# A change to a kernel

A Trainium2 kernel in Tile for eight cores. Each change is traced through the code before it is run; then its result is given, and at the end why.

## The inputs

From the reference program:

~~~python
kernel_name = 'mk_flamingo_gated_d1_seqx_r8_f94d82'
~~~

The reference program's inputs, by name, type and shape, before any split over the cores:

~~~text
x: bfloat16 [64, 128, 128]
ctx_1024: bfloat16 [64, 77, 128]
g_xattn: bfloat16 [1]
g_ffn: bfloat16 [1]
L0_xattn_Wk: bfloat16 [128, 128]
L0_xattn_Wq: bfloat16 [128, 128]
L0_xattn_Wv: bfloat16 [128, 128]
L0_ffn_sim_matrix: bfloat16 [128, 16]
L0_ffn_gates: bfloat16 [16]
L0_ffn_q_proj: bfloat16 [16, 128, 128]
L0_ffn_k_proj: bfloat16 [16, 128, 128]
L0_ffn_v_proj: bfloat16 [16, 128, 128]
L0_ffn_o_proj: bfloat16 [16, 128, 128]
~~~

## The kernel

This version passes the check below.

~~~python
import concourse.bass as bass
from concourse import mybir
from contextlib import ExitStack
from concourse.masks import make_identity
from concourse.libnrt import PhysicalAddress, logical_to_physical_core_id
from concourse.replica_groups import get_dma_mask_from_physical
BF = mybir.dt.bfloat16
F32 = mybir.dt.float32
ALU = mybir.AluOpType
ACTF = mybir.ActivationFunctionType
AX = mybir.AxisListType
ET = mybir.EngineType
NB = 8
C = 128
E = 16
EP = 8
CTX = 77
EPS = 1e-5
LN2 = 0.6931471805599453
RS = 1.0 / (128.0 ** 0.5)
GROUPS = [[0], [1, 2], [3, 4], [5, 6], [7]]
NG = len(GROUPS)
VIA_PE = (0, 1)
def input_shard_spec():
    ax = ("core_a", "core_b", "hbm")
    return {"x": (ax, None, None), "ctx_1024": (ax, None, None)}
def kernel(tc, ins, outs):
    nc = tc.nc
    out = outs[0]
    x, ctx = ins["x"], ins["ctx_1024"]
    V_, A_, P_ = nc.vector, nc.scalar, nc.gpsimd
    with ExitStack() as es:
        cp = es.enter_context(tc.sbuf_pool(name="const", bufs=1))
        sb = es.enter_context(tc.sbuf_pool(name="work", bufs=3))
        keep = es.enter_context(tc.sbuf_pool(name="keep", bufs=1))
        dr = es.enter_context(tc.tile_pool(name="dram", bufs=1, space=bass.MemoryType.DRAM))
        psm = es.enter_context(tc.psum_pool(name="psm", bufs=5))
        pbg = es.enter_context(tc.psum_pool(name="pbg", bufs=1))
        def small(shape, dt, name):
            return psm.tile(shape, dt, name=name, tag="sm")
        def const(shape, dt, name):
            return cp.tile(shape, dt, name=name)
        recv = [keep.tile([128, 8, len(gr) * C], BF, name=f"recv{p}") for p, gr in enumerate(GROUPS)]
        cc = es.enter_context(tc.collective(replica_groups=[list(range(8))], shared_outs=[r[:] for r in recv], sems=NG))
        xs0 = const([128, 1, C], BF, "xs0")
        xs1 = const([128, NB - 1, C], BF, "xs1")
        cx0 = const([CTX, 1, C], BF, "cx0")
        cx1 = const([CTX, NB - 1, C], BF, "cx1")
        wq = const([128, 128], BF, "wq")
        wk = const([128, 128], BF, "wk")
        wv = const([128, 128], BF, "wv")
        sim = const([64, 2, E], BF, "sim")
        gts = const([128, E], BF, "gts")
        gx = const([128, 1], BF, "gx")
        gf = const([128, 1], BF, "gf")
        wts = {n: [const([128, EP // 2, 2, 128], BF, f"W{n}{i}") for i in range(2)] for n in "qkvo"}
        def xs(b):
            return xs0[:, 0, :] if b == 0 else xs1[:, b - 1, :]
        def cx(b):
            return cx0[:, 0, :] if b == 0 else cx1[:, b - 1, :]
        def wt(n_, ep, j):
            return wts[n_][ep // 4][:, ep % 4, j, :]
        ident = const([128, 128], BF, "ident")
        ones = const([64, 64], F32, "ones")
        lb = const([128, 1], F32, "lb")
        lb12 = const([128, 1], F32, "lb12")
        Sel = const([128, 2, 2, 64], BF, "Sel")
        mv1 = const([128, NB, 2], F32, "mv1")
        rs1 = const([128, NB], F32, "rs1")
        xc = [keep.tile([128, C], F32, name=f"xc{b}") for b in range(NB)]
        rq = const([128, 6], F32, "rq")
        rqm = const([128, 2], F32, "rqm")
        wqc = const([128, 128], BF, "wqc")
        AT = const([128, 128], BF, "AT")
        vm6 = const([128, 6], F32, "vm6")
        vm = const([128, 2], F32, "vm")
        wvE = const([128, C + 1], BF, "wvE")
        sn = const([64, 2, E], BF, "sn")
        sg = const([128, E], F32, "sg")
        sq = const([64, 2, E], F32, "sq")
        rn = const([64, E], F32, "rn")
        tgx = const([128, 1], F32, "tgx")
        tgf = const([128, 1], F32, "tgf")
        xT, cT, G, V = {}, {}, {}, {}
        def stats1(lo, hi):
            for b in range(lo, hi):
                st = sb.tile([128, 6], F32, name=f"st1_{b}", tag="st1")
                V_.bn_stats(out=st[:], in_=xs(b))
                V_.bn_aggr(out=mv1[:, b, :], in_=st[:])
                P_.tensor_scalar(out=xc[b][:], in0=xs(b), scalar1=mv1[:, b, 0:1], scalar2=None, op0=ALU.subtract)
        def scale1(lo, hi):
            r = rs1[:, lo:hi]
            V_.tensor_scalar(out=r, in0=mv1[:, lo:hi, 1], scalar1=EPS, scalar2=128.0, op0=ALU.add, op1=ALU.mult)
            A_.activation(out=r, in_=r, func=ACTF.Ln)
            A_.activation(out=r, in_=r, func=ACTF.Exp, scale=-0.5)
        def tr_x(bs, name):
            ps = small([128, len(bs), 128], BF, "psX" + name)
            for i, b in enumerate(bs):
                nc.tensor.transpose(out=ps[:, i, :], in_=xs(b), identity=ident[:])
            t_ = const([128, len(bs), 128], BF, "xT" + name)
            A_.copy(out=t_[:], in_=ps[:])
            for i, b in enumerate(bs):
                xT[b] = t_[:, i, :]
        def tr_ctx(bs, name):
            ps = small([128, len(bs), CTX + 1], BF, "psC" + name)
            for i, b in enumerate(bs):
                nc.tensor.transpose(out=ps[:, i, 0:CTX], in_=cx(b), identity=ident[0:CTX, 0:CTX])
            t_ = const([128, len(bs), CTX], BF, "cT" + name)
            A_.copy(out=t_[:], in_=ps[:, :, 0:CTX])
            for i, b in enumerate(bs):
                cT[b] = t_[:, i, :]
            return t_
        def keys(t_, bs, lo, hi, name):
            n = hi - lo
            g = const([128, n, CTX], BF, "G" + name)
            ps = small([128, n, CTX], F32, f"psG{name}")
            nc.tensor.matmul(ps[:], lhsT=AT[:], rhs=t_[:, lo:hi, :], start=True, stop=True)
            A_.copy(out=g[:], in_=ps[:])
            for i in range(n):
                G[bs[lo + i]] = g[:, i, :]
        def values(bs, name):
            ps = small([CTX, len(bs), C + 1], F32, "psV" + name)
            for i, b in enumerate(bs):
                nc.tensor.matmul(ps[:, i, :], lhsT=cT[b], rhs=wvE[:], start=True, stop=True)
            v = const([CTX, len(bs), C + 1], BF, "V" + name)
            A_.mul(out=v[:], in_=ps[:], mul=tgx[0:CTX, 0:1])
            for i, b in enumerate(bs):
                V[b] = v[:, i, :]
        def tanh_tail(t_):
            V_.tensor_scalar(out=t_[:], in0=t_[:], scalar1=1.0, scalar2=None, op0=ALU.add)
            V_.reciprocal(out=t_[:], in_=t_[:])
            V_.tensor_scalar(out=t_[:], in0=t_[:], scalar1=-2.0, scalar2=1.0, op0=ALU.mult, op1=ALU.add)
        state = [dict() for _ in range(NG)]
        def front(p):
            d = state[p]
            bs = GROUPS[p]
            n = len(bs)
            b0 = bs[0]
            R = range(n)
            psS = small([128, n, CTX], F32, f"psS{p}")
            for i in R:
                nc.tensor.matmul(psS[:, i, :], lhsT=xT[bs[i]], rhs=G[bs[i]], start=True, stop=True)
            yield
            nb = sb.tile([128, n], F32, name=f"nb{p}", tag="nb")
            V_.tensor_reduce(out=nb[:], in_=psS[:], axis=AX.X, op=ALU.max, negate=True)
            V_.tensor_tensor(out=nb[:], in0=nb[:], in1=rs1[:, b0:b0 + n], op=ALU.mult)
            yield
            P = sb.tile([128, n, CTX], BF, name=f"P{p}", tag="P")
            al = sb.tile([128, n], F32, name=f"al{p}", tag="al")
            for i in R:
                A_.activation(out=P[:, i, :], in_=psS[:, i, :], func=ACTF.Exp, scale=rs1[:, b0 + i:b0 + i + 1], bias=nb[:, i:i + 1], accum_out=al[:, i:i + 1])
            yield
            psP = small([CTX, n, 128], BF, f"psP{p}")
            for i in R:
                nc.tensor.transpose(out=psP[:, i, :], in_=P[:, i, :], identity=ident[:])
            V_.reciprocal(out=al[:], in_=al[:])
            yield
            PT = sb.tile([CTX, n, 128], BF, name=f"PT{p}", tag="PT")
            A_.copy(out=PT[:], in_=psP[:])
            yield
            psAt = small([128, n, C + 1], F32, f"psAt{p}")
            for i in R:
                nc.tensor.matmul(psAt[:, i, :], lhsT=PT[:, i, :], rhs=V[bs[i]], start=True, stop=True)
            yield
            x1c = keep.tile([128, n, C], BF, name=f"x1c{p}")
            for i in R:
                V_.scalar_tensor_tensor(out=x1c[:, i, :], in0=psAt[:, i, 0:C], scalar=al[:, i:i + 1], in1=xc[bs[i]][:], op0=ALU.mult, op1=ALU.add)
            yield
            psH = small([128, 2, n, 128], BF, f"psH{p}")
            for i in R:
                for j in range(2):
                    for s in range(2):
                        nc.tensor.transpose(out=psH[64 * s:64 * s + 64, j, i, :], in_=x1c[:, i, :].rearrange("t (r j) -> t j r", j=2)[:, j, :], identity=ident[:], tile_position=(0, 64 * s))
            ssq = sb.tile([128, n], F32, name=f"ssq{p}", tag="ssq")
            junk = sb.tile([128, n, C], BF, name=f"junk{p}", tag="junk")
            for i in R:
                A_.activation(out=junk[:, i, :], in_=x1c[:, i, :], func=ACTF.Square, accum_out=ssq[:, i:i + 1])
            yield
            hT = sb.tile([128, 2, n, 128], BF, name=f"hT{p}", tag="hT")
            V_.tensor_copy(out=hT[:], in_=psH[:])
            yield
            r2 = keep.tile([128, 2, n], F32, name=f"r2{p}")
            V_.tensor_scalar(out=r2[:, 1, :], in0=ssq[:], scalar1=1.0 / C, scalar2=1e-24 / 128.0 * EPS, op0=ALU.mult, op1=ALU.max)
            V_.tensor_scalar(out=r2[:, 0, :], in0=ssq[:], scalar1=1.0 / C, scalar2=EPS, op0=ALU.mult, op1=ALU.add)
            psL = small([128, n, E], F32, f"psL{p}")
            for i in R:
                for j in range(2):
                    nc.tensor.matmul(psL[:, i, :], lhsT=hT[0:64, j, i, :], rhs=sn[:, j, :], start=j == 0, stop=j == 1)
            A_.activation(out=r2[:], in_=r2[:], func=ACTF.Ln, scale=2.0 ** 40)
            A_.activation(out=r2[:], in_=r2[:], func=ACTF.Exp, scale=-0.5, bias=lb[:, 0:1])
            yield
            L = sb.tile([128, n, E], F32, name=f"L{p}", tag="L")
            m8 = sb.tile([128, n, 8], F32, name=f"m8{p}", tag="m8")
            for i in R:
                V_.scalar_tensor_tensor(out=L[:, i, :], in0=psL[:, i, :], scalar=r2[:, 1, i:i + 1], in1=sg[:], op0=ALU.mult, op1=ALU.subtract)
            for i in R:
                V_.max(out=m8[:, i, :], in_=L[:, i, :])
            yield
            mp = sb.tile([128, n], F32, name=f"mp{p}", tag="mp")
            V_.tensor_scalar(out=mp[:], in0=m8[:, :, 0], scalar1=0.0, scalar2=None, op0=ALU.max)
            ex = sb.tile([128, n, E], F32, name=f"ex{p}", tag="ex")
            for i in R:
                V_.tensor_scalar(out=ex[:, i, :], in0=L[:, i, :], scalar1=0.0, scalar2=mp[:, i:i + 1], op0=ALU.max, op1=ALU.subtract)
            A_.activation(out=ex[:], in_=ex[:], func=ACTF.Exp)
            c4 = sb.tile([128, n], F32, name=f"c4{p}", tag="c4")
            V_.tensor_scalar(out=c4[:], in0=m8[:, :, 0], scalar1=0.0, scalar2=4.0, op0=ALU.is_gt, op1=ALU.mult)
            thr = sb.tile([128, n], F32, name=f"th{p}", tag="th")
            for i in R:
                V_.tensor_scalar(out=thr[:, i:i + 1], in0=c4[:, i:i + 1], scalar1=m8[:, i, 1:2], scalar2=1e-37, op0=ALU.add, op1=ALU.min)
            m1 = keep.tile([128, n], F32, name=f"m1_{p}")
            for i in R:
                V_.scalar_tensor_tensor(out=m1[:, i:i + 1], in0=psAt[:, i, C:C + 1], scalar=al[:, i:i + 1], in1=mv1[:, b0 + i, 0:1], op0=ALU.mult, op1=ALU.add)
            yield
            sw = sb.tile([128, n], F32, name=f"sw{p}", tag="sw")
            for i in R:
                V_.scalar_tensor_tensor(out=ex[:, i, :], in0=L[:, i, :], scalar=thr[:, i:i + 1], in1=ex[:, i, :], op0=ALU.is_ge, op1=ALU.mult, accum_out=sw[:, i:i + 1])
            V_.reciprocal(out=sw[:], in_=sw[:])
            yield
            if p in VIA_PE:
                wr = sb.tile([128, n, 8, 2, EP], BF, name=f"wr{p}", tag=f"wr{p}")
            else:
                wr = sb.tile([128, 2, EP, n], BF, name=f"wr{p}", tag="wr")
            for i in R:
                src = ex[:, i, :].rearrange("t (ep s) -> t s ep", s=2)
                dst = wr[:, :, :, i]
                if p in VIA_PE:
                    dst = wr[:, i]
                    src = src.unsqueeze(1).to_broadcast([128, 8, 2, EP])
                V_.tensor_scalar(out=dst, in0=src, scalar1=sw[:, i:i + 1], scalar2=r2[:, 0, i:i + 1], op0=ALU.mult, op1=ALU.mult)
            W = keep.tile([128, EP, n, 128], BF, name=f"W{p}")
            Z = sb.tile([128, EP, 2, n, 128], BF, name=f"Z{p}", tag="Z")
            d.update(W=W, r2=r2, Z=Z)
            def zmul(e0, e1):
                k = e1 - e0
                V_.tensor_tensor(out=Z[:, e0:e1].rearrange("q e j b t -> q e j (b t)"),
                                     in0=W[:, e0:e1].rearrange("q e b t -> q e (b t)").unsqueeze(2).to_broadcast([128, k, 2, n * 128]),
                                     in1=hT[:].rearrange("q j b t -> q j (b t)").unsqueeze(1).to_broadcast([128, k, 2, n * 128]), op=ALU.mult)
            if p in VIA_PE:
                psT = small([128, n, 128], BF, f"psT{p}")
                for i in R:
                    nc.tensor.transpose(out=psT[:, i, :], in_=wr[:, i].rearrange("t d s ep -> t (d s ep)"), identity=ident[:])
                yield
                wT = sb.tile([128, n, 128], BF, name=f"wT{p}", tag="wTp")
                V_.tensor_copy(out=wT[:], in_=psT[:])
                yield
                pw = [small([128, 2, n, 128], F32, f"psB{p}_{g_}") for g_ in range(4)]
                for i in range(2):
                    for g_ in range(4):
                        r_ = slice(32 * g_, 32 * g_ + 32)
                        nc.tensor.matmul(pw[g_][:, i], lhsT=Sel[r_, i], rhs=wT[r_], start=True, stop=True, tile_position=(32 * g_, 0))
                yield
                for g_ in range(4):
                    A_.copy(out=W[:, 2 * g_:2 * g_ + 2], in_=pw[g_][:])
                    zmul(2 * g_, 2 * g_ + 2)
                    yield
            else:
                psT = small([n * E, 128], BF, f"psT{p}")
                nc.tensor.transpose(out=psT[:], in_=wr[:].rearrange("t s ep b -> t (s ep b)"), identity=ident[:])
                yield
                wT = sb.tile([n * E, 128], BF, name=f"wT{p}", tag="wTd")
                V_.tensor_copy(out=wT[:], in_=psT[:])
                wd = dr.tile([n * E, 128], BF, name=f"wd{p}")
                nc.sync.dma_start(out=wd[:], in_=wT[:])
                for s in range(2):
                    nc.sync.dma_start(out=W[64 * s:64 * s + 64].rearrange("q e b t -> q (e b t)"),
                                      in_=wd[8 * n * s:8 * n * (s + 1), :].rearrange("r t -> (r t)").partition_broadcast(64))
                for _ in range(6):
                    yield
                for q in range(0, EP, 2):
                    zmul(q, q + 2)
                    yield
            x1r = keep.tile([128, n, C], F32, name=f"x1r{p}")
            for i in R:
                P_.tensor_scalar(out=x1r[:, i, :], in0=x1c[:, i, :], scalar1=m1[:, i:i + 1], scalar2=None, op0=ALU.add)
            d.update(x1r=x1r)
            yield
        def qkv(p):
            d = state[p]
            n = len(GROUPS[p])
            Z = d["Z"]
            psQK = pbg.tile([128, 2, n, 128], F32, name=f"psQK{p}", tag="qk")
            psV = pbg.tile([128, n, 128], F32, name=f"psVV{p}", tag="v")
            for ep in range(EP):
                for j in range(2):
                    f, l = ep + j == 0, ep == EP - 1 and j == 1
                    nc.tensor.matmul(psQK[:, 0], lhsT=wt("q", ep, j), rhs=Z[:, ep, j], start=f, stop=l, skip_group_check=True)
                    nc.tensor.matmul(psQK[:, 1], lhsT=wt("k", ep, j), rhs=Z[:, ep, j], start=False, stop=l, skip_group_check=True)
                    for i in range(n):
                        nc.tensor.matmul(psV[:, i, :], lhsT=Z[:, ep, j, i, :], rhs=wt("v", ep, j), start=f and i == 0, stop=l, skip_group_check=True)
                if ep < EP - 1:
                    yield
            qk = sb.tile([128, 2, n, 128], BF, name=f"qk{p}", tag="qk")
            v = sb.tile([128, n, 128], BF, name=f"v{p}", tag="vv")
            A_.copy(out=qk[:], in_=psQK[:])
            V_.tensor_copy(out=v[:], in_=psV[:])
            d.update(qk=qk, v=v)
            yield
        def attn(p):
            d = state[p]
            n = len(GROUPS[p])
            R = range(n)
            qk = d["qk"]
            psS = small([128, n, 128], F32, f"psS2{p}")
            for i in R:
                nc.tensor.matmul(psS[:, i, :], lhsT=qk[:, 0, i, :], rhs=qk[:, 1, i, :], start=True, stop=True)
            yield
            mx = sb.tile([128, n], F32, name=f"mx2{p}", tag="mx2")
            V_.tensor_reduce(out=mx[:], in_=psS[:], axis=AX.X, op=ALU.max, negate=True)
            V_.tensor_scalar(out=mx[:], in0=mx[:], scalar1=RS, scalar2=None, op0=ALU.mult)
            P = sb.tile([128, n, 128], BF, name=f"P2{p}", tag="P2")
            al2 = sb.tile([128, n], F32, name=f"al2{p}", tag="al2")
            for i in R:
                A_.activation(out=P[:, i, :], in_=psS[:, i, :], func=ACTF.Exp, scale=RS, bias=mx[:, i:i + 1], accum_out=al2[:, i:i + 1])
            yield
            psP = small([128, n, 128], BF, f"psP2{p}")
            for i in R:
                nc.tensor.transpose(out=psP[:, i, :], in_=P[:, i, :], identity=ident[:])
            PT = sb.tile([128, n, 128], BF, name=f"PT2{p}", tag="PT2")
            A_.copy(out=PT[:], in_=psP[:])
            yield
            psO = small([128, 2, n, 128], F32, f"psO{p}")
            for i in R:
                for j in range(2):
                    for s in range(2):
                        nc.tensor.matmul(psO[64 * s:64 * s + 64, j, i, :], lhsT=d["v"][:, i, :].rearrange("t (r j) -> t j r", j=2)[:, j, :], rhs=PT[:, i, :], start=True, stop=True, tile_position=(0, 64 * s))
            oT = sb.tile([128, 2, n, 128], BF, name=f"oT{p}", tag="oT")
            A_.copy(out=oT[:], in_=psO[:])
            V_.tensor_tensor(out=al2[:], in0=al2[:], in1=d["r2"][:, 0, :], op=ALU.mult)
            V_.reciprocal(out=al2[:], in_=al2[:])
            V_.tensor_scalar(out=al2[:], in0=al2[:], scalar1=tgf[:, 0:1], scalar2=None, op0=ALU.mult)
            yield
            Z2 = sb.tile([128, EP, 2, n, 128], BF, name=f"Z2{p}", tag="Z2")
            d.update(Z2=Z2, al2=al2)
            W = d["W"]
            for e0 in range(0, EP, 2):
                V_.tensor_tensor(out=Z2[:, e0:e0 + 2].rearrange("q e j b t -> q e j (b t)"),
                                 in0=W[:, e0:e0 + 2].rearrange("q e b t -> q e (b t)").unsqueeze(2).to_broadcast([128, 2, 2, n * 128]),
                                 in1=oT[:].rearrange("q j b t -> q j (b t)").unsqueeze(1).to_broadcast([128, 2, 2, n * 128]), op=ALU.mult)
                if e0 == EP // 2 - 2:
                    yield
            yield
        def oproj(p):
            d = state[p]
            n = len(GROUPS[p])
            ob = keep.tile([128, n, C], BF, name=f"ob{p}")
            ps = pbg.tile([128, n, 128], F32, name=f"psOo{p}", tag="o")
            for ep in range(EP):
                for j in range(2):
                    for i in range(n):
                        nc.tensor.matmul(ps[:, i, :], lhsT=d["Z2"][:, ep, j, i, :], rhs=wt("o", ep, j), start=ep + j + i == 0, stop=ep == EP - 1 and j == 1, skip_group_check=True)
                if ep % 4 == 3:
                    yield
            for i in range(n):
                V_.scalar_tensor_tensor(out=ob[:, i, :], in0=ps[:, i, :], scalar=d["al2"][:, i:i + 1], in1=d["x1r"][:, i, :], op0=ALU.mult, op1=ALU.add)
            d.update(ob=ob)
            yield
        entry = []
        def send(p):
            ob = state[p]["ob"]
            bs = GROUPS[p]
            for arm in tc.SwitchCoreId([ET.Pool, ET.SP], n=128):
                rank = arm.logical % 8
                home = arm.logical - rank
                if rank == 0:
                    if not entry:
                        cc.wait_entry_barrier(synchronizes=[r[:] for r in recv])
                    tot = 0
                    for r in range(1, 8):
                        m = get_dma_mask_from_physical(
                            logical_to_physical_core_id(home + r, arm.node_id_4), arm.pa.phys)
                        tot += bin(m).count("1")
                    nc.sync.dma_start(out=out[bs[0]:bs[0] + len(bs), :, :].rearrange("b t c -> t b c"), in_=ob[:])
                    cc.wait_inc(cc.sems[p], tot, acquire=[recv[p][:]])
                    for i, b in enumerate(bs):
                        nc.sync.dma_start(out=out.rearrange("(r b) t c -> b t r c", r=8)[b, :, 1:8, :], in_=recv[p][:, 1:8, i * C:(i + 1) * C])
                else:
                    dst = PhysicalAddress.from_phys(logical_to_physical_core_id(home, arm.node_id_4), node_id=arm.node_id_4)
                    m = get_dma_mask_from_physical(arm.pa.phys, dst.phys)
                    cc.remote_dma(recv[p][:, rank, :], ob[:].rearrange("t i c -> t (i c)"), remote_sem=cc.sems[p],
                                  pid=dst.pnc, routing_id=dst.rid, dma_engine_mask=m)
            entry.append(p)
        def run(main, *rest):
            for _ in main:
                for g_ in rest:
                    next(g_, None)
        def chain(*gs):
            for g_ in gs:
                for _ in g_:
                    yield
        def drain(*gs):
            for g_ in gs:
                for _ in g_:
                    pass
        F = [front(p) for p in range(NG)]
        f0 = lambda: next(F[0], None)
        f1 = lambda: next(F[1], None)
        B1 = list(range(1, NB))
        with tc.manual_schedule(engines={ET.PE, ET.DVE, ET.Activation, ET.Pool, ET.SP}):
            xr = x.rearrange("b t c -> t b c")
            cr = ctx.rearrange("b p c -> p b c")
            nc.sync.dma_start(out=wq[:], in_=ins["L0_xattn_Wq"][:, :])
            A_.dma_start(out=wk[:], in_=ins["L0_xattn_Wk"][:, :])
            A_.preload_act_table_set("natural_log_exp_and_others")
            make_identity(nc, ident[:])
            P_.dma_start(out=gx[:], in_=ins["g_xattn"][:].partition_broadcast(128))
            P_.dma_start(out=sim[:], in_=ins["L0_ffn_sim_matrix"].rearrange("(r j) e -> r j e", j=2))
            P_.dma_start(out=gts[:], in_=ins["L0_ffn_gates"][:].partition_broadcast(128))
            P_.dma_start(out=gf[:], in_=ins["g_ffn"][:].partition_broadcast(128))
            nc.sync.dma_start(out=cx0[:], in_=cr[:, 0:1, :])
            nc.sync.dma_start(out=xs0[:], in_=xr[:, 0:1, :])
            nc.sync.dma_start(out=wv[:], in_=ins["L0_xattn_Wv"][:, :])
            nc.sync.dma_start(out=cx1[:], in_=cr[:, 1:NB, :])
            nc.sync.dma_start(out=xs1[:], in_=xr[:, 1:NB, :])
            for grp in ((0, "qkv"), (1, "qkv"), (0, "o"), (1, "o")):
                for n_ in grp[1]:
                    src = ins[f"L0_ffn_{n_}_proj"].rearrange("e c h -> (e c h)").rearrange("(ep q f) -> q ep f", ep=EP, f=256)
                    nc.sync.dma_start(out=wts[n_][grp[0]][:].rearrange("q e j h -> q e (j h)"), in_=src[:, grp[0] * 4:grp[0] * 4 + 4, :])
            V_.memset(ones[:], 1.0)
            V_.memset(lb[:], 20.0 * LN2)
            V_.memset(lb12[:], 12.0 * LN2)
            V_.bn_stats(out=rq[:], in_=wq[:])
            V_.bn_aggr(out=rqm[:], in_=rq[:])
            V_.tensor_scalar(out=wqc[:], in0=wq[:], scalar1=rqm[:, 0:1], scalar2=None, op0=ALU.subtract)
            psA = small([128, 128], F32, "psA")
            nc.tensor.matmul(psA[:], lhsT=wk[:], rhs=wqc[:], start=True, stop=True)
            t0 = tr_ctx([0], "0")
            tr_x([0], "0")
            V_.tensor_copy(out=AT[:], in_=psA[:])
            stats1(0, 1)
            keys(t0, [0], 0, 1, "0")
            scale1(0, 1)
            f0()
            A_.activation(out=tgx[:], in_=gx[:], func=ACTF.Exp, scale=2.0)
            psW = small([128, 128], BF, "psW")
            nc.tensor.transpose(out=psW[:], in_=wv[:], identity=ident[:])
            V_.bn_stats(out=vm6[:], in_=psW[:])
            V_.bn_aggr(out=vm[:], in_=vm6[:])
            f0()
            f0()
            V_.tensor_scalar(out=wvE[:, 0:C], in0=psW[:], scalar1=vm[:, 0:1], scalar2=None, op0=ALU.subtract)
            V_.tensor_copy(out=wvE[:, C:C + 1], in_=vm[:, 0:1])
            tanh_tail(tgx)
            t1 = tr_ctx(B1, "1")
            values([0], "0")
            f0()
            V_.tensor_tensor(out=sq[:], in0=sim[:], in1=sim[:], op=ALU.mult)
            stats1(1, 3)
            f0()
            f0()
            tr_x([1, 2], "1")
            keys(t1, B1, 0, 2, "1")
            f0()
            scale1(1, 3)
            psN = small([64, E], F32, "psN")
            for j in range(2):
                nc.tensor.matmul(psN[:], lhsT=ones[:], rhs=sq[:, j, :], start=j == 0, stop=j == 1)
            V_.tensor_scalar(out=rn[:], in0=psN[:], scalar1=1e-24, scalar2=None, op0=ALU.max)
            A_.activation(out=rn[:], in_=rn[:], func=ACTF.Ln, scale=2.0 ** 24)
            A_.activation(out=rn[:], in_=rn[:], func=ACTF.Exp, scale=-0.5, bias=lb12[0:64, 0:1])
            f0()
            f0()
            V_.scalar_tensor_tensor(out=sn[:], in0=sim[:], scalar=RS, in1=rn[:].unsqueeze(1).to_broadcast([64, 2, E]), op0=ALU.mult, op1=ALU.mult)
            A_.activation(out=sg[:], in_=gts[:], func=ACTF.Exp, scale=-1.0)
            V_.tensor_scalar(out=sg[:], in0=sg[:], scalar1=1.0, scalar2=None, op0=ALU.add)
            V_.reciprocal(out=sg[:], in_=sg[:])
            f0()
            f1()
            values([1, 2], "1")
            P_.memset(Sel[:], 0.0)
            for g_ in range(4):
                s_ = Sel[32 * g_:32 * g_ + 32]
                P_.affine_select(out=s_, in_=s_, compare_op=ALU.not_equal, fill=1.0, base=-2 * g_,
                                 pattern=[[-1, 2], [-8, 2], [0, 64]], channel_multiplier=1)
            f0()
            f1()
            f0()
            f1()
            f0()
            f0()
            f1()
            f0()
            f1()
            f0()
            f1()
            f0()
            f1()
            drain(F[0])
        stats1(3, 5)
        scale1(3, 5)
        tr_x([3, 4], "2")
        keys(t1, B1, 2, 4, "2")
        values([3, 4], "2")
        run(F[1], F[2])
        drain(F[2])
        drain(qkv(0))
        stats1(5, NB)
        scale1(5, NB)
        tr_x([5, 6, 7], "3")
        keys(t1, B1, 4, 7, "3")
        values([5, 6], "3")
        values([7], "4")
        A_.activation(out=tgf[:], in_=gf[:], func=ACTF.Exp, scale=2.0)
        tanh_tail(tgf)
        run(F[3], F[4])
        drain(F[4])
        drain(attn(0))
        drain(qkv(1))
        drain(attn(1))
        drain(oproj(0))
        drain(qkv(2))
        drain(attn(2))
        drain(oproj(1))
        drain(qkv(3))
        send(0)
        send(1)
        drain(attn(3))
        drain(qkv(4))
        drain(oproj(2))
        send(2)
        drain(attn(4))
        drain(oproj(3))
        send(3)
        drain(oproj(4))
        send(4)
~~~

## The check

Each version is built for the chip and then run in the instruction-level simulator with its race detector on. The run must end, and the outputs must be finite and agree with the reference within bounds. A version can fail by a data race, a semaphore race, a deadlock, NaN or inf, wrong values, a read of memory that it has not written, or a refusal by the build. The simulator fills memory that was never written with NaN and refuses most reads of bytes that still belong to an earlier tile. Tile gives a tile its slot at its first write; tiles of one tag take their slots in the order in which the code first writes them, while other ready work may be reordered; a deadlock over slots is found when the kernel is built. The race detector takes semaphore waits and drains, with what follows from them, as order. Queue order serves between TensorE's matmuls and transposes, except in the row-tile case below; on another engine it does not order a compute instruction's write after an earlier compute instruction's read, whatever the distance. It also counts as data races, when nothing orders them, two engines on one PSUM bank and 32-partition quadrant, reads included; two matmuls from different row tiles of one tiling mode into one bank and quadrant; and two Pool instructions in which different Q7 cores both read or both write the same 16 partitions, the cores being counted from each operand's start partition. A wait on an engine's compute instruction covers its earlier compute instructions. Most reads of SBUF or PSUM bytes last written under another tensor's name are refused, padding included.

## Change 1, to the kernel above

~~~diff
--- before.py
+++ after.py
@@ -20,6 +20,10 @@
 RS = 1.0 / (128.0 ** 0.5)
 GROUPS = [[0], [1, 2], [3, 4], [5, 6], [7]]
 NG = len(GROUPS)
+DMA_ROUNDS = 7
+QKV0 = 17
+FSTART = {0: 0, 1: 5, 2: 9, 3: 15, 4: 21}
+SENDS = {}
 VIA_PE = (0, 1)
 def input_shard_spec():
     ax = ("core_a", "core_b", "hbm")
@@ -165,6 +169,7 @@
             x1c = keep.tile([128, n, C], BF, name=f"x1c{p}")
             for i in R:
                 V_.scalar_tensor_tensor(out=x1c[:, i, :], in0=psAt[:, i, 0:C], scalar=al[:, i:i + 1], in1=xc[bs[i]][:], op0=ALU.mult, op1=ALU.add)
+            m1 = keep.tile([128, n], F32, name=f"m1_{p}")
             yield
             psH = small([128, 2, n, 128], BF, f"psH{p}")
             for i in R:
@@ -175,9 +180,14 @@
             junk = sb.tile([128, n, C], BF, name=f"junk{p}", tag="junk")
             for i in R:
                 A_.activation(out=junk[:, i, :], in_=x1c[:, i, :], func=ACTF.Square, accum_out=ssq[:, i:i + 1])
+            for i in R:
+                A_.activation(out=m1[:, i:i + 1], in_=psAt[:, i, C:C + 1], func=ACTF.Identity, scale=al[:, i:i + 1], bias=mv1[:, b0 + i, 0:1])
             yield
             hT = sb.tile([128, 2, n, 128], BF, name=f"hT{p}", tag="hT")
-            V_.tensor_copy(out=hT[:], in_=psH[:])
+            if p == 0:
+                V_.tensor_copy(out=hT[:], in_=psH[:])
+            else:
+                A_.copy(out=hT[:], in_=psH[:])
             yield
             r2 = keep.tile([128, 2, n], F32, name=f"r2{p}")
             V_.tensor_scalar(out=r2[:, 1, :], in0=ssq[:], scalar1=1.0 / C, scalar2=1e-24 / 128.0 * EPS, op0=ALU.mult, op1=ALU.max)
@@ -203,13 +213,11 @@
                 V_.tensor_scalar(out=ex[:, i, :], in0=L[:, i, :], scalar1=0.0, scalar2=mp[:, i:i + 1], op0=ALU.max, op1=ALU.subtract)
             A_.activation(out=ex[:], in_=ex[:], func=ACTF.Exp)
             c4 = sb.tile([128, n], F32, name=f"c4{p}", tag="c4")
-            V_.tensor_scalar(out=c4[:], in0=m8[:, :, 0], scalar1=0.0, scalar2=4.0, op0=ALU.is_gt, op1=ALU.mult)
+            eng = V_ if p == 0 else P_
+            eng.tensor_scalar(out=c4[:], in0=m8[:, :, 0], scalar1=0.0, scalar2=4.0, op0=ALU.is_gt, op1=ALU.mult)
             thr = sb.tile([128, n], F32, name=f"th{p}", tag="th")
             for i in R:
-                V_.tensor_scalar(out=thr[:, i:i + 1], in0=c4[:, i:i + 1], scalar1=m8[:, i, 1:2], scalar2=1e-37, op0=ALU.add, op1=ALU.min)
-            m1 = keep.tile([128, n], F32, name=f"m1_{p}")
-            for i in R:
-                V_.scalar_tensor_tensor(out=m1[:, i:i + 1], in0=psAt[:, i, C:C + 1], scalar=al[:, i:i + 1], in1=mv1[:, b0 + i, 0:1], op0=ALU.mult, op1=ALU.add)
+                eng.tensor_scalar(out=thr[:, i:i + 1], in0=c4[:, i:i + 1], scalar1=m8[:, i, 1:2], scalar2=1e-37, op0=ALU.add, op1=ALU.min)
             yield
             sw = sb.tile([128, n], F32, name=f"sw{p}", tag="sw")
             for i in R:
@@ -230,9 +238,9 @@
             W = keep.tile([128, EP, n, 128], BF, name=f"W{p}")
             Z = sb.tile([128, EP, 2, n, 128], BF, name=f"Z{p}", tag="Z")
             d.update(W=W, r2=r2, Z=Z)
-            def zmul(e0, e1):
+            def zmul(e0, e1, eng=V_):
                 k = e1 - e0
-                V_.tensor_tensor(out=Z[:, e0:e1].rearrange("q e j b t -> q e j (b t)"),
+                eng.tensor_tensor(out=Z[:, e0:e1].rearrange("q e j b t -> q e j (b t)"),
                                      in0=W[:, e0:e1].rearrange("q e b t -> q e (b t)").unsqueeze(2).to_broadcast([128, k, 2, n * 128]),
                                      in1=hT[:].rearrange("q j b t -> q j (b t)").unsqueeze(1).to_broadcast([128, k, 2, n * 128]), op=ALU.mult)
             if p in VIA_PE:
@@ -243,14 +251,28 @@
                 wT = sb.tile([128, n, 128], BF, name=f"wT{p}", tag="wTp")
                 V_.tensor_copy(out=wT[:], in_=psT[:])
                 yield
-                pw = [small([128, 2, n, 128], F32, f"psB{p}_{g_}") for g_ in range(4)]
-                for i in range(2):
+                tags = ("qk", "v", "o", None) if p == 0 else ("o", None, None, "o")
+                pw = [None] * 4
+                def spread(gs):
+                    for g_ in gs:
+                        if tags[g_]:
+                            pw[g_] = pbg.tile([128, 2, n, 128], F32, name=f"psB{p}_{g_}", tag=tags[g_])
+                        else:
+                            pw[g_] = small([128, 2, n, 128], F32, f"psB{p}_{g_}")
+                    for i in range(2):
+                        for g_ in gs:
+                            r_ = slice(32 * g_, 32 * g_ + 32)
+                            nc.tensor.matmul(pw[g_][:, i], lhsT=Sel[r_, i], rhs=wT[r_], start=True, stop=True, tile_position=(32 * g_, 0))
+                spread(range(4) if p == 0 else range(3))
+                yield
+                if p == 0:
                     for g_ in range(4):
-                        r_ = slice(32 * g_, 32 * g_ + 32)
-                        nc.tensor.matmul(pw[g_][:, i], lhsT=Sel[r_, i], rhs=wT[r_], start=True, stop=True, tile_position=(32 * g_, 0))
-                yield
+                        A_.copy(out=W[:, 2 * g_:2 * g_ + 2], in_=pw[g_][:])
                 for g_ in range(4):
-                    A_.copy(out=W[:, 2 * g_:2 * g_ + 2], in_=pw[g_][:])
+                    if p > 0:
+                        if g_ == 1:
+                            spread([3])
+                        A_.copy(out=W[:, 2 * g_:2 * g_ + 2], in_=pw[g_][:])
                     zmul(2 * g_, 2 * g_ + 2)
                     yield
             else:
@@ -264,9 +286,10 @@
                 for s in range(2):
                     nc.sync.dma_start(out=W[64 * s:64 * s + 64].rearrange("q e b t -> q (e b t)"),
                                       in_=wd[8 * n * s:8 * n * (s + 1), :].rearrange("r t -> (r t)").partition_broadcast(64))
-                for _ in range(6):
+                for _ in range(DMA_ROUNDS):
                     yield
-                for q in range(0, EP, 2):
+                zmul(6, 8, P_)
+                for q in range(0, EP - 2, 2):
                     zmul(q, q + 2)
                     yield
             x1r = keep.tile([128, n, C], F32, name=f"x1r{p}")
@@ -291,7 +314,7 @@
                     yield
             qk = sb.tile([128, 2, n, 128], BF, name=f"qk{p}", tag="qk")
             v = sb.tile([128, n, 128], BF, name=f"v{p}", tag="vv")
-            A_.copy(out=qk[:], in_=psQK[:])
+            A_.mul(out=qk[:], in_=psQK[:], mul=RS ** 0.5)
             V_.tensor_copy(out=v[:], in_=psV[:])
             d.update(qk=qk, v=v)
             yield
@@ -306,11 +329,10 @@
             yield
             mx = sb.tile([128, n], F32, name=f"mx2{p}", tag="mx2")
             V_.tensor_reduce(out=mx[:], in_=psS[:], axis=AX.X, op=ALU.max, negate=True)
-            V_.tensor_scalar(out=mx[:], in0=mx[:], scalar1=RS, scalar2=None, op0=ALU.mult)
             P = sb.tile([128, n, 128], BF, name=f"P2{p}", tag="P2")
             al2 = sb.tile([128, n], F32, name=f"al2{p}", tag="al2")
             for i in R:
-                A_.activation(out=P[:, i, :], in_=psS[:, i, :], func=ACTF.Exp, scale=RS, bias=mx[:, i:i + 1], accum_out=al2[:, i:i + 1])
+                A_.activation(out=P[:, i, :], in_=psS[:, i, :], func=ACTF.Exp, bias=mx[:, i:i + 1], accum_out=al2[:, i:i + 1])
             yield
             psP = small([128, n, 128], BF, f"psP2{p}")
             for i in R:
@@ -325,20 +347,24 @@
                         nc.tensor.matmul(psO[64 * s:64 * s + 64, j, i, :], lhsT=d["v"][:, i, :].rearrange("t (r j) -> t j r", j=2)[:, j, :], rhs=PT[:, i, :], start=True, stop=True, tile_position=(0, 64 * s))
             oT = sb.tile([128, 2, n, 128], BF, name=f"oT{p}", tag="oT")
             A_.copy(out=oT[:], in_=psO[:])
-            V_.tensor_tensor(out=al2[:], in0=al2[:], in1=d["r2"][:, 0, :], op=ALU.mult)
+            P_.tensor_tensor(out=al2[:], in0=al2[:], in1=d["r2"][:, 0, :], op=ALU.mult)
             V_.reciprocal(out=al2[:], in_=al2[:])
-            V_.tensor_scalar(out=al2[:], in0=al2[:], scalar1=tgf[:, 0:1], scalar2=None, op0=ALU.mult)
+            P_.tensor_scalar(out=al2[:], in0=al2[:], scalar1=tgf[:, 0:1], scalar2=None, op0=ALU.mult)
             yield
             Z2 = sb.tile([128, EP, 2, n, 128], BF, name=f"Z2{p}", tag="Z2")
             d.update(Z2=Z2, al2=al2)
             W = d["W"]
-            for e0 in range(0, EP, 2):
-                V_.tensor_tensor(out=Z2[:, e0:e0 + 2].rearrange("q e j b t -> q e j (b t)"),
-                                 in0=W[:, e0:e0 + 2].rearrange("q e b t -> q e (b t)").unsqueeze(2).to_broadcast([128, 2, 2, n * 128]),
-                                 in1=oT[:].rearrange("q j b t -> q j (b t)").unsqueeze(1).to_broadcast([128, 2, 2, n * 128]), op=ALU.mult)
-                if e0 == EP // 2 - 2:
-                    yield
-            yield
+            pool = p in (1, 2)
+            def z2mul(e0, e1, eng):
+                k = e1 - e0
+                eng.tensor_tensor(out=Z2[:, e0:e1].rearrange("q e j b t -> q e j (b t)"),
+                                  in0=W[:, e0:e1].rearrange("q e b t -> q e (b t)").unsqueeze(2).to_broadcast([128, k, 2, n * 128]),
+                                  in1=oT[:].rearrange("q j b t -> q j (b t)").unsqueeze(1).to_broadcast([128, k, 2, n * 128]), op=ALU.mult)
+            if pool:
+                z2mul(6, 8, P_)
+            for e0 in range(0, EP - 2 * pool, 2):
+                z2mul(e0, e0 + 2, V_)
+                yield
         def oproj(p):
             d = state[p]
             n = len(GROUPS[p])
@@ -354,10 +380,20 @@
                 V_.scalar_tensor_tensor(out=ob[:, i, :], in0=ps[:, i, :], scalar=d["al2"][:, i:i + 1], in1=d["x1r"][:, i, :], op0=ALU.mult, op1=ALU.add)
             d.update(ob=ob)
             yield
-        entry = []
         def send(p):
             ob = state[p]["ob"]
+            for arm in tc.SwitchCoreId([ET.Pool], n=128):
+                rank = arm.logical % 8
+                home = arm.logical - rank
+                if rank:
+                    dst = PhysicalAddress.from_phys(logical_to_physical_core_id(home, arm.node_id_4), node_id=arm.node_id_4)
+                    m = get_dma_mask_from_physical(arm.pa.phys, dst.phys)
+                    cc.remote_dma(recv[p][:, rank, :], ob[:].rearrange("t i c -> t (i c)"), remote_sem=cc.sems[p],
+                                  pid=dst.pnc, routing_id=dst.rid, dma_engine_mask=m)
+        entry = []
+        def store(p):
             bs = GROUPS[p]
+            ob = state[p]["ob"]
             for arm in tc.SwitchCoreId([ET.Pool, ET.SP], n=128):
                 rank = arm.logical % 8
                 home = arm.logical - rank
@@ -373,11 +409,6 @@
                     cc.wait_inc(cc.sems[p], tot, acquire=[recv[p][:]])
                     for i, b in enumerate(bs):
                         nc.sync.dma_start(out=out.rearrange("(r b) t c -> b t r c", r=8)[b, :, 1:8, :], in_=recv[p][:, 1:8, i * C:(i + 1) * C])
-                else:
-                    dst = PhysicalAddress.from_phys(logical_to_physical_core_id(home, arm.node_id_4), node_id=arm.node_id_4)
-                    m = get_dma_mask_from_physical(arm.pa.phys, dst.phys)
-                    cc.remote_dma(recv[p][:, rank, :], ob[:].rearrange("t i c -> t (i c)"), remote_sem=cc.sems[p],
-                                  pid=dst.pnc, routing_id=dst.rid, dma_engine_mask=m)
             entry.append(p)
         def run(main, *rest):
             for _ in main:
@@ -392,8 +423,6 @@
                 for _ in g_:
                     pass
         F = [front(p) for p in range(NG)]
-        f0 = lambda: next(F[0], None)
-        f1 = lambda: next(F[1], None)
         B1 = list(range(1, NB))
         with tc.manual_schedule(engines={ET.PE, ET.DVE, ET.Activation, ET.Pool, ET.SP}):
             xr = x.rearrange("b t c -> t b c")
@@ -429,96 +458,120 @@
             stats1(0, 1)
             keys(t0, [0], 0, 1, "0")
             scale1(0, 1)
-            f0()
-            A_.activation(out=tgx[:], in_=gx[:], func=ACTF.Exp, scale=2.0)
-            psW = small([128, 128], BF, "psW")
-            nc.tensor.transpose(out=psW[:], in_=wv[:], identity=ident[:])
-            V_.bn_stats(out=vm6[:], in_=psW[:])
-            V_.bn_aggr(out=vm[:], in_=vm6[:])
-            f0()
-            f0()
-            V_.tensor_scalar(out=wvE[:, 0:C], in0=psW[:], scalar1=vm[:, 0:1], scalar2=None, op0=ALU.subtract)
-            V_.tensor_copy(out=wvE[:, C:C + 1], in_=vm[:, 0:1])
-            tanh_tail(tgx)
-            t1 = tr_ctx(B1, "1")
-            values([0], "0")
-            f0()
-            V_.tensor_tensor(out=sq[:], in0=sim[:], in1=sim[:], op=ALU.mult)
-            stats1(1, 3)
-            f0()
-            f0()
-            tr_x([1, 2], "1")
-            keys(t1, B1, 0, 2, "1")
-            f0()
-            scale1(1, 3)
-            psN = small([64, E], F32, "psN")
-            for j in range(2):
-                nc.tensor.matmul(psN[:], lhsT=ones[:], rhs=sq[:, j, :], start=j == 0, stop=j == 1)
-            V_.tensor_scalar(out=rn[:], in0=psN[:], scalar1=1e-24, scalar2=None, op0=ALU.max)
-            A_.activation(out=rn[:], in_=rn[:], func=ACTF.Ln, scale=2.0 ** 24)
-            A_.activation(out=rn[:], in_=rn[:], func=ACTF.Exp, scale=-0.5, bias=lb12[0:64, 0:1])
-            f0()
-            f0()
-            V_.scalar_tensor_tensor(out=sn[:], in0=sim[:], scalar=RS, in1=rn[:].unsqueeze(1).to_broadcast([64, 2, E]), op0=ALU.mult, op1=ALU.mult)
-            A_.activation(out=sg[:], in_=gts[:], func=ACTF.Exp, scale=-1.0)
-            V_.tensor_scalar(out=sg[:], in0=sg[:], scalar1=1.0, scalar2=None, op0=ALU.add)
-            V_.reciprocal(out=sg[:], in_=sg[:])
-            f0()
-            f1()
-            values([1, 2], "1")
-            P_.memset(Sel[:], 0.0)
-            for g_ in range(4):
-                s_ = Sel[32 * g_:32 * g_ + 32]
-                P_.affine_select(out=s_, in_=s_, compare_op=ALU.not_equal, fill=1.0, base=-2 * g_,
-                                 pattern=[[-1, 2], [-8, 2], [0, 64]], channel_multiplier=1)
-            f0()
-            f1()
-            f0()
-            f1()
-            f0()
-            f0()
-            f1()
-            f0()
-            f1()
-            f0()
-            f1()
-            f0()
-            f1()
-            drain(F[0])
-        stats1(3, 5)
-        scale1(3, 5)
-        tr_x([3, 4], "2")
-        keys(t1, B1, 2, 4, "2")
-        values([3, 4], "2")
-        run(F[1], F[2])
-        drain(F[2])
-        drain(qkv(0))
-        stats1(5, NB)
-        scale1(5, NB)
-        tr_x([5, 6, 7], "3")
-        keys(t1, B1, 4, 7, "3")
-        values([5, 6], "3")
-        values([7], "4")
-        A_.activation(out=tgf[:], in_=gf[:], func=ACTF.Exp, scale=2.0)
-        tanh_tail(tgf)
-        run(F[3], F[4])
-        drain(F[4])
-        drain(attn(0))
-        drain(qkv(1))
-        drain(attn(1))
-        drain(oproj(0))
-        drain(qkv(2))
-        drain(attn(2))
-        drain(oproj(1))
-        drain(qkv(3))
-        send(0)
-        send(1)
-        drain(attn(3))
-        drain(qkv(4))
-        drain(oproj(2))
-        send(2)
-        drain(attn(4))
-        drain(oproj(3))
-        send(3)
-        drain(oproj(4))
-        send(4)
+            hooks = {}
+            def at(r):
+                def deco(f):
+                    hooks.setdefault(r, []).append(f)
+                    return f
+                return deco
+            @at(1)
+            def _():
+                A_.activation(out=tgx[:], in_=gx[:], func=ACTF.Exp, scale=2.0)
+                psW = small([128, 128], BF, "psW")
+                nc.tensor.transpose(out=psW[:], in_=wv[:], identity=ident[:])
+                V_.bn_stats(out=vm6[:], in_=psW[:])
+                V_.bn_aggr(out=vm[:], in_=vm6[:])
+                hooks["psW"] = psW
+            @at(3)
+            def _():
+                psW = hooks["psW"]
+                V_.tensor_scalar(out=wvE[:, 0:C], in0=psW[:], scalar1=vm[:, 0:1], scalar2=None, op0=ALU.subtract)
+                V_.tensor_copy(out=wvE[:, C:C + 1], in_=vm[:, 0:1])
+                tanh_tail(tgx)
+                values([0], "0")
+            @at(4)
+            def _():
+                hooks["t1"] = tr_ctx(B1, "1")
+                V_.tensor_tensor(out=sq[:], in0=sim[:], in1=sim[:], op=ALU.mult)
+                stats1(1, 2)
+            @at(5)
+            def _():
+                tr_x([1, 2], "1")
+                stats1(2, 3)
+                keys(hooks["t1"], B1, 0, 2, "1")
+            @at(6)
+            def _():
+                scale1(1, 3)
+                psN = small([64, E], F32, "psN")
+                for j in range(2):
+                    nc.tensor.matmul(psN[:], lhsT=ones[:], rhs=sq[:, j, :], start=j == 0, stop=j == 1)
+                V_.tensor_scalar(out=rn[:], in0=psN[:], scalar1=1e-24, scalar2=None, op0=ALU.max)
+            @at(8)
+            def _():
+                A_.activation(out=rn[:], in_=rn[:], func=ACTF.Ln, scale=2.0 ** 24)
+                A_.activation(out=rn[:], in_=rn[:], func=ACTF.Exp, scale=-0.5, bias=lb12[0:64, 0:1])
+                V_.scalar_tensor_tensor(out=sn[:], in0=sim[:], scalar=RS, in1=rn[:].unsqueeze(1).to_broadcast([64, 2, E]), op0=ALU.mult, op1=ALU.mult)
+                A_.activation(out=sg[:], in_=gts[:], func=ACTF.Exp, scale=-1.0)
+            @at(9)
+            def _():
+                V_.tensor_scalar(out=sg[:], in0=sg[:], scalar1=1.0, scalar2=None, op0=ALU.add)
+                V_.reciprocal(out=sg[:], in_=sg[:])
+                values([1, 2], "1")
+                P_.memset(Sel[:], 0.0)
+                for g_ in range(4):
+                    s_ = Sel[32 * g_:32 * g_ + 32]
+                    P_.affine_select(out=s_, in_=s_, compare_op=ALU.not_equal, fill=1.0, base=-2 * g_,
+                                     pattern=[[-1, 2], [-8, 2], [0, 64]], channel_multiplier=1)
+            @at(8)
+            def _():
+                tr_x([3, 4], "2")
+                keys(hooks["t1"], B1, 2, 4, "2")
+                stats1(3, 4)
+            @at(11)
+            def _():
+                stats1(4, 5)
+                scale1(3, 5)
+            @at(13)
+            def _():
+                values([3, 4], "2")
+            @at(14)
+            def _():
+                tr_x([5, 6, 7], "3")
+                stats1(5, 6)
+            @at(15)
+            def _():
+                keys(hooks["t1"], B1, 4, 7, "3")
+                stats1(6, 7)
+            @at(17)
+            def _():
+                stats1(7, 8)
+                scale1(5, 8)
+                values([5, 6], "3")
+                values([7], "4")
+            @at(20)
+            def _():
+                A_.activation(out=tgf[:], in_=gf[:], func=ACTF.Exp, scale=2.0)
+                tanh_tail(tgf)
+            mains = chain(qkv(0), qkv(1), qkv(2), oproj(0), qkv(3), qkv(4), oproj(1), oproj(2), oproj(3))
+            A = {}
+            done_main = False
+            r = 0
+            while not done_main:
+                if r >= QKV0:
+                    done_main = next(mains, 1) == 1
+                for f in hooks.get(r, []):
+                    f()
+                for p in range(NG):
+                    if p not in A and "v" in state[p]:
+                        A[p] = attn(p)
+                    elif p in A:
+                        next(A[p], None)
+                for p in range(NG):
+                    if r >= FSTART[p]:
+                        next(F[p], None)
+                if r in SENDS:
+                    for p in SENDS[r]:
+                        send(p)
+                r += 1
+            for p in range(NG):
+                drain(A[p])
+            for p in range(4):
+                if not any(p in v for v in SENDS.values()):
+                    send(p)
+            store(0)
+            store(1)
+            store(2)
+            drain(oproj(4))
+            send(4)
+            store(3)
+            store(4)
~~~

### Trace

1. The hunks, in order.
- Constants: `DMA_ROUNDS = 7`, `QKV0 = 17`, `FSTART`, and an empty `SENDS`.
- `front`: `m1` moves to an ACT Identity read of `psAt`. `hT` goes to ACT for p > 0. `c4` and `thr` go to Pool for p > 0.
- Spread: `psB*` moves partly into the `pbg` tags `qk`, `v`, `o`. For p = 1, `psB1_3` is written late. `zmul(6, 8, P_)` runs on Pool for the DMA groups.
- `qkv`/`attn`: `RS ** 0.5` is folded into `qk`. Two `al2` operations move to Pool, and one Z2 slice moves for p in (1, 2).
- `send` is split into `send` (remote DMA) and `store` (rank 0).
- The hand-written order becomes a round loop with hooks, and all of it now sits inside `manual_schedule`.

2. Scaling. `qk` is multiplied by `RS ** 0.5` on both q and k, so the scores already carry RS. Dropping `scale=RS` and the `mx` multiply matches this. Since `v` is unscaled, the output is unchanged. Closed.

3. Engine legality. The Pool operands are `m8`, `c4`, `thr`, `al2`, `r2`, `tgf`, `W`, `hT`, `oT`, `Z`, `Z2`, all in SBUF. The Trainium skill's PSUM page bars Pool from PSUM, and none of these is there. The ACT Identity reads `psAt` in PSUM, with `al` and `mv1` as `[128, 1]` operands. `al` is inverted at step k3, before k7. Closed.

4. Front steps, with k = r - FSTART[p]:
- k0 `psS`; k1 `nb`; k2 `P`; k3 `psP`; k4 `PT`; k5 `psAt`; k6 `x1c`; k7 `psH` and `m1`; k8 `hT`; k9 `psL`; k10 `L`; k11 to k13 up to `psT`; k14 `wT`.
- PE path: k15 spread, k16 to k19 copy and `zmul`, k20 `x1r`.
- DMA path: k14 to k20 are the seven yields, k21 to k23 `zmul`, k24 `x1r`.

5. Main steps from r = 17. Each `qkv` has 8 yields and each `oproj` has 3.
- qkv0 17-24, qkv1 25-32, qkv2 33-40, oproj0 41-43.
- qkv3 44-51, qkv4 52-59, oproj1 60-62, oproj2 63-65, oproj3 66-68; r = 69 ends the loop.
- Z0 is written r16-19 and its slices ep 0, 1, 2 are read at r17, r18, r19. Z1 is written r21-24 and read from r25; Z2 (group 2's Z) r30-32, read from r33; Z3 r36-38, read from r44; Z4 r42-44, read from r52.
Every Z read follows its write.

6. PSUM slots of tag `sm`, five. Is a sixth ever needed?
- r15: `psL1`, `psAt2`, `psG3`, `psB0_3`, then `psS3` after `psL1` has been read.
- r21: `psB1_1`, `psB1_2`, `psAt3`, `psS4`, which is four.
- r22: the copy of `psB1_1` comes first, then `psT2` and `psH3` make five.
- `psB1_3` in tag `o` waits for the copy of `psB1_0`, which is issued one round earlier at r21. `psQK0` and `psVV0` follow `psB0_0` and `psB0_1`, copied at r16.
No cycle.

7. Work tags with three slots. `Z2_3` at r56 follows oproj0's last read at r42. `Z2_4` at r64 follows oproj1's at r61.
- `al2` is tighter. `al2_4` is first written on ACT at r61, yet `al2_1` is last read by `ob` on DVE at r62.
- That DVE instruction needs the oproj1 matmuls, issued before attention 4's r61 step, and nothing from the waiting ACT write.
- The DVE instruction ahead of it, `mx` of group 4, needs only the r60 matmul. With order kept per engine, the wait is met.
Any stricter order across engines is not shown by the printed lines.

8. Operands of each front against the hooks. Hooks run before fronts within a round.
- Group 1: `psS1` at r5 needs `xT` and `G` of 1, 2, made by `@at(5)`. `nb1` at r6 reads `rs1[:, 1:3]`, written by `scale1(1, 3)` in `@at(6)`. Good.
- `values([1, 2], "1")` at r9 precedes `psAt1` at r10. `sn` (r8) precedes `psL0` at r9, and `sg` (r9) precedes `L0` at r10.
- `xT` and `G` of 3, 4 come at r8, before `psS2` at r9. `values([3, 4], "2")` at r13 precedes `psAt2` at r14.

9. Group 2's `rs1`: is it written before `nb2`? `FSTART` holds `2: 9`, so k1 runs at r10. It executes `V_.tensor_tensor(out=nb[:], in0=nb[:], in1=rs1[:, b0:b0 + n], op=ALU.mult)` with b0 = 3 and n = 2, so it reads `rs1[:, 3:5]`.
- The writers of `rs1` are the `scale1` calls only. `scale1(0, 1)` comes before the loop and `scale1(1, 3)` at r6. `scale1(3, 5)` is in `@at(11)`, after `stats1(4, 5)`.
- So the read at r10 is traced one round before the write at r11. No hook at r10 exists.
- Tile orders accesses as the code issues them. The later write becomes a write after a read, so it cannot supply the value.

10. Could that read hold anything else? `rs1` is one `const` tile, `[128, NB]`, which has its slot from `scale1(0, 1)`. Columns 3 and 4 have no earlier writer, as no memset covers them. The simulator's fill there is NaN.
- `nb2` becomes NaN in both columns, and it is the `bias` of the Exp that makes `P2` (front) and `al`. Each result is Exp of NaN, which the Trainium skill's ScalarE page gives as NaN for exp.
- That reaches `PT`, `psAt2`, `x1c` and the output of batches 3 and 4.

11. Group 3 has the same gap. `FSTART` 15 puts `nb3` at r16 reading `rs1[:, 5:7]`, while `scale1(5, 8)` is in `@at(17)`. Group 4's `nb4` at r22 is safe. Other early reads close: `xc` of 3, 4 is written by r11, before `x1c` of group 2 at r15, and `mv1` likewise before `m1`.

12. Sends. `SENDS` is empty, so `send(0)` to `send(3)` follow the loop, after `ob3` at r68. `store(0)` is first to call `wait_entry_barrier` on rank 0, and each remote DMA increments its own `cc.sems[p]`. The stores wait for `tot` as before. No fault is visible here.

13. Weighing. The unwritten `rs1[:, 3:5]` at r10 is certain on every schedule and is met first; group 3 repeats it. The `al2` wait is only a tight spot. The bytes lie in a tile that already has a slot and had no earlier owner, so the forecast is NaN on the way rather than a refused stale read, though the root is a read before its write.

Verdict before the run: it produces NaN or inf (chance of passing: 3 in 100).

### Result

The version read memory that it had not written, or went out of bounds.

~~~text
concourse.bass_interp.WorkerFailure: Worker process crashed during simulation: 1 (exit code 1), 2 (exit code 1), 3 (exit code 1), 4 (exit code 1), 5 (exit code 1), 6 (exit code 1), 7 (exit code 1), 8 (exit code 1)
Worker 1 raised RuntimeError: Attempt to read data for sbuf tensor rs1_144 (id: 36) accessed memory that's uninitialized
(The other workers' errors are in this exception's `raised`, and on stderr.)
~~~

## Trying a fix

Steps 9 and 11 found it: the message's `rs1_144` is `rs1`, unwritten in columns 3 and 4 when `nb2` reads it at r10. The simulator refuses that read before any NaN spreads. Both `scale1(3, 5)` and `scale1(5, 8)` must precede their readers, each one round earlier, with their statistics.

~~~diff
--- before.py
+++ after.py
@@ -518,5 +518,5 @@
                 keys(hooks["t1"], B1, 2, 4, "2")
                 stats1(3, 4)
-            @at(11)
+            @at(10)
             def _():
                 stats1(4, 5)
@@ -533,8 +533,10 @@
                 keys(hooks["t1"], B1, 4, 7, "3")
                 stats1(6, 7)
-            @at(17)
+            @at(16)
             def _():
                 stats1(7, 8)
                 scale1(5, 8)
+            @at(17)
+            def _():
                 values([5, 6], "3")
                 values([7], "4")
~~~

Hooks run before fronts in a round, so `rs1[:, 3:5]` is written before `nb2` at r10 and `rs1[:, 5:8]` before `nb3` at r16. The moved calls use no PSUM tile, and `values` stays at r17, so the order of tag `sm` is unchanged. The build had already accepted the slots. What remains is a fault hidden behind the first, such as one in the split sends or in the Pool work; none was found in the printed lines. Chance of passing: 84 in 100.

The patched version passed the check.

The run confirms that the read error is gone with both writers moved; it does not test either hunk alone, and the patched version was not run on a chip. The patch cures the fault and gives up no part of the change. Starting groups 2 and 3 one round later in `FSTART` would be another place, but would shift their whole fronts. The try names columns 3 and 4; the message names no columns, so they come from the code.

## Why change 1 failed

The deciding rule comes from the code and the check: Tile orders a read only after writes already traced, and the simulator refuses most reads of bytes never written, this VectorE read of `rs1` among them. Before the change, `scale1(3, 5)` and `scale1(5, NB)` stood ahead of `run(F[1], F[2])` and `run(F[3], F[4])`, so program order protected them.

A chip would read leftover bytes (not run). `nb` is only the softmax shift, and the Exp's `scale` is read after the write, so a moderate value would cancel, but a large or NaN one would spoil the output.

The trace in hindsight. The cause was found, but the outcome was misjudged: the simulator refused the read instead of letting NaN flow. Step 9 decided it, and step 11 found the same gap for group 3, which the patched version also moves.

Step 10 is false in "`nb2` becomes NaN in both columns" and in "That reaches `PT`, `psAt2`, `x1c`": the run stops at the read of `rs1`. Step 13 is false in "the forecast is NaN on the way rather than a refused stale read": the message says the access was "uninitialized", a refusal that needs no earlier owner.

The `al2` wait left open in step 7 stands in the patched version, which passed.

To carry over. When straight-line code becomes a table of rounds, compute for each staggered generator the round of its every read and compare it with the round of the hook that writes those columns, counting which runs first within a round. A constant tile that is filled a few columns at a time needs this check per column range.
